# First version of a hand-synchronised two-layer graph attention kernel: five engine programs pipelined over pairs of graphs

A Trainium2 kernel in raw Bass, reviewed for correctness before it was run.

## The reference

~~~python
import numpy as np
import jax
import jax.numpy as jnp
def _softmax(x, axis=-1):
    return jax.nn.softmax(x, axis=axis)
def _gelu(x):
    return jax.nn.gelu(x, approximate=True)
def _silu(x):
    return jax.nn.silu(x)
def _sigmoid(x):
    return jax.nn.sigmoid(x)
def _layernorm(x, axis=-1, eps=1e-05):
    m = jnp.mean(x, axis=axis, keepdims=True)
    v = jnp.var(x, axis=axis, keepdims=True)
    return (x - m) / jnp.sqrt(v + eps)
def _scatter_add(tgt, idx, src, axis=0):
    return tgt.at[idx].add(src)
def _segment_sum(src, seg, n):
    return jax.ops.segment_sum(src, seg, n)
kernel_name = 'mk_adj_seq_d2_adj_r2_aeff53'
def setup_inputs(seed: int=0):
    np.random.seed(seed)
    _w = jnp.asarray
    def _rec_inputs():
        import jax
        import jax.numpy as jnp
        _gk = jax.random.key(seed)
        x = -0.0002928 + 1 * jax.random.normal(jax.random.fold_in(_gk, 1), (64, 128, 256), jnp.float32)
        _w = (1.0 + jnp.arange(128, dtype=jnp.float32)) ** (-0.5)
        _w = _w / _w.mean()
        _pij = jnp.clip(0.125 * _w[:, None] * _w[None, :], 0.0, 1.0)
        _a = jax.random.uniform(jax.random.fold_in(_gk, 2), (64, 128, 128)) < _pij
        _a = jnp.logical_or(_a, jnp.eye(128, dtype=bool))
        adj = _a.astype(jnp.int32)
        return (x, adj)
    x, adj = _rec_inputs()
    def _L0_gnn_setup():
        import jax, jax.numpy as jnp
        import numpy as np
        B, N, D, H = (4, 1024, 256, 8)
        HD = D // H
        EPS = 1e-05
        key = jax.random.key(seed)
        ks = jax.random.split(key, 12)
        x = jax.random.normal(ks[0], (B, N, D), dtype=jnp.float32)
        adj = jax.random.randint(ks[1], (B, N, N), 0, 2, dtype=jnp.int32)
        adj = jnp.maximum(adj, jnp.eye(N, dtype=jnp.int32)[None, :, :])
        s = 1.0 / np.sqrt(D)
        Wq = jax.random.uniform(ks[2], (D, D), jnp.float32, -s, s)
        bq = jnp.zeros((D,), jnp.float32)
        Wk = jax.random.uniform(ks[3], (D, D), jnp.float32, -s, s)
        bk = jnp.zeros((D,), jnp.float32)
        Wv = jax.random.uniform(ks[4], (D, D), jnp.float32, -s, s)
        bv = jnp.zeros((D,), jnp.float32)
        Wo = jax.random.uniform(ks[5], (D, D), jnp.float32, -s, s)
        bo = jnp.zeros((D,), jnp.float32)
        gamma = jnp.ones((D,), jnp.float32)
        beta = jnp.zeros((D,), jnp.float32)
        return {'x': x, 'adj': adj, 'Wq': Wq, 'bq': bq, 'Wk': Wk, 'bk': bk, 'Wv': Wv, 'bv': bv, 'Wo': Wo, 'bo': bo, 'gamma': gamma, 'beta': beta}
    _L0_gnn_all = _L0_gnn_setup()
    _L0_gnn_in = {k: v for k, v in _L0_gnn_all.items() if k in ('Wq', 'bq', 'Wk', 'bk', 'Wv', 'bv', 'Wo', 'bo', 'gamma', 'beta')}
    del _L0_gnn_all
    def _L1_gnn_setup():
        import jax, jax.numpy as jnp
        import numpy as np
        HIDDEN = 256
        NHEADS = 8
        ALPHA = 0.1
        NUM_HOP = 4
        MASK_VAL = -16384.0
        LN_EPS = 1e-05
        key = jax.random.key(seed)
        ks = jax.random.split(key, 10)
        B, N, H = (8, 512, HIDDEN)
        s = 1.0 / np.sqrt(H)
        x = jax.random.normal(ks[0], (B, N, H), dtype=jnp.float32)
        adj = jax.random.randint(ks[1], (B, N, N), 0, 2, dtype=jnp.int32)
        Wq = jax.random.uniform(ks[2], (H, H), jnp.float32, -s, s)
        bq = jax.random.uniform(ks[3], (H,), jnp.float32, -s, s)
        Wk = jax.random.uniform(ks[4], (H, H), jnp.float32, -s, s)
        bk = jax.random.uniform(ks[5], (H,), jnp.float32, -s, s)
        Wv = jax.random.uniform(ks[6], (H, H), jnp.float32, -s, s)
        bv = jax.random.uniform(ks[7], (H,), jnp.float32, -s, s)
        gamma = jnp.ones((H,), jnp.float32)
        beta = jnp.zeros((H,), jnp.float32)
        return {'x': x, 'adj': adj, 'Wq': Wq, 'bq': bq, 'Wk': Wk, 'bk': bk, 'Wv': Wv, 'bv': bv, 'gamma': gamma, 'beta': beta}
    _L1_gnn_all = _L1_gnn_setup()
    _L1_gnn_in = {k: v for k, v in _L1_gnn_all.items() if k in ('Wq', 'bq', 'Wk', 'bk', 'Wv', 'bv', 'gamma', 'beta')}
    del _L1_gnn_all
    return {'x': x, 'adj': adj, 'L0_gnn_Wq': _L0_gnn_in['Wq'], 'L0_gnn_bq': _L0_gnn_in['bq'], 'L0_gnn_Wk': _L0_gnn_in['Wk'], 'L0_gnn_bk': _L0_gnn_in['bk'], 'L0_gnn_Wv': _L0_gnn_in['Wv'], 'L0_gnn_bv': _L0_gnn_in['bv'], 'L0_gnn_Wo': _L0_gnn_in['Wo'], 'L0_gnn_bo': _L0_gnn_in['bo'], 'L0_gnn_gamma': _L0_gnn_in['gamma'], 'L0_gnn_beta': _L0_gnn_in['beta'], 'L1_gnn_Wq': _L1_gnn_in['Wq'], 'L1_gnn_bq': _L1_gnn_in['bq'], 'L1_gnn_Wk': _L1_gnn_in['Wk'], 'L1_gnn_bk': _L1_gnn_in['bk'], 'L1_gnn_Wv': _L1_gnn_in['Wv'], 'L1_gnn_bv': _L1_gnn_in['bv'], 'L1_gnn_gamma': _L1_gnn_in['gamma'], 'L1_gnn_beta': _L1_gnn_in['beta']}
def reference(x, adj, L0_gnn_Wq, L0_gnn_bq, L0_gnn_Wk, L0_gnn_bk, L0_gnn_Wv, L0_gnn_bv, L0_gnn_Wo, L0_gnn_bo, L0_gnn_gamma, L0_gnn_beta, L1_gnn_Wq, L1_gnn_bq, L1_gnn_Wk, L1_gnn_bk, L1_gnn_Wv, L1_gnn_bv, L1_gnn_gamma, L1_gnn_beta):
    import jax
    import jax.numpy as jnp
    def _L0_gnn_ref(x, adj, Wq, bq, Wk, bk, Wv, bv, Wo, bo, gamma, beta):
        import jax, jax.numpy as jnp
        import numpy as np
        B, N, D, H = (4, 1024, 256, 8)
        HD = D // H
        EPS = 1e-05
        b, n, d = x.shape
        scale = 1.0 / np.sqrt(HD).astype(np.float32)
        q = (x @ Wq + bq).reshape(b, n, H, HD)
        k = (x @ Wk + bk).reshape(b, n, H, HD)
        v = (x @ Wv + bv).reshape(b, n, H, HD)
        scores = jnp.einsum('bnhd,bmhd->bhnm', q, k) * scale
        mask = (adj == 0)[:, None, :, :]
        scores = jnp.where(mask, jnp.float32(-jnp.inf), scores)
        attn = jax.nn.softmax(scores, axis=-1)
        h = jnp.einsum('bhnm,bmhd->bnhd', attn, v).reshape(b, n, d)
        h = h @ Wo + bo
        y = h + x
        mu = jnp.mean(y, axis=-1, keepdims=True)
        var = jnp.mean(jnp.square(y - mu), axis=-1, keepdims=True)
        return (y - mu) * jax.lax.rsqrt(var + EPS) * gamma + beta
    def _L1_gnn_ref(x, adj, Wq, bq, Wk, bk, Wv, bv, gamma, beta):
        import jax, jax.numpy as jnp
        import numpy as np
        HIDDEN = 256
        NHEADS = 8
        ALPHA = 0.1
        NUM_HOP = 4
        MASK_VAL = -16384.0
        LN_EPS = 1e-05
        B, N, H = x.shape
        u = H // NHEADS
        q = x @ Wq.T + bq
        k = x @ Wk.T + bk
        v = x @ Wv.T + bv
        qh = q.reshape(B, N, NHEADS, u).transpose(0, 2, 1, 3)
        kh = k.reshape(B, N, NHEADS, u).transpose(0, 2, 1, 3)
        vh = v.reshape(B, N, NHEADS, u).transpose(0, 2, 1, 3)
        scores = jnp.einsum('bhnd,bhmd->bhnm', qh, kh)
        mask = (adj == 0)[:, None, :, :]
        scores = jnp.where(mask, MASK_VAL, scores)
        pros = jax.nn.softmax(scores, axis=-1)
        z_init = vh
        z = z_init
        for _ in range(NUM_HOP):
            z = (1.0 - ALPHA) * jnp.einsum('bhnm,bhmd->bhnd', pros, z) + ALPHA * z_init
        h_prime = z.transpose(0, 2, 1, 3).reshape(B, N, H)
        y = x + h_prime
        mu = jnp.mean(y, axis=-1, keepdims=True)
        var = jnp.mean((y - mu) ** 2, axis=-1, keepdims=True)
        return (y - mu) / jnp.sqrt(var + LN_EPS) * gamma + beta
    x = _L0_gnn_ref(x, adj, L0_gnn_Wq, L0_gnn_bq, L0_gnn_Wk, L0_gnn_bk, L0_gnn_Wv, L0_gnn_bv, L0_gnn_Wo, L0_gnn_bo, L0_gnn_gamma, L0_gnn_beta)
    x = _L1_gnn_ref(x, adj, L1_gnn_Wq, L1_gnn_bq, L1_gnn_Wk, L1_gnn_bk, L1_gnn_Wv, L1_gnn_bv, L1_gnn_gamma, L1_gnn_beta)
    return x
_drawn_inputs = setup_inputs
def setup_inputs(seed=0):
    import zlib
    import numpy as np
    out = dict(_drawn_inputs(seed))
    spreads = {'L0_gnn_bq': (0.0, 0.8),
     'L0_gnn_bk': (0.0, 0.8),
     'L0_gnn_bv': (0.0, 0.1),
     'L0_gnn_bo': (0.0, 0.1),
     'L0_gnn_gamma': (1.0, 0.2),
     'L0_gnn_beta': (0.0, 0.1),
     'L1_gnn_gamma': (1.0, 0.2),
     'L1_gnn_beta': (0.0, 0.1)}
    factors = {'L1_gnn_bq': 6.282, 'L1_gnn_bk': 8.0}
    for name, (base, spread) in spreads.items():
        noise = np.random.default_rng([zlib.crc32(name.encode()), seed]).standard_normal(out[name].shape)
        drawn = base * np.exp(spread * noise) if base else spread * noise
        out[name] = jnp.asarray(drawn.astype(out[name].dtype))
    for name, factor in factors.items():
        out[name] = (out[name] * factor).astype(out[name].dtype)
    return out
~~~

## The kernel

A first version; none has passed the check yet.

The kernel computes both masked-attention layers for 64 graphs, two graphs per trip. In one trip it overlaps layer 1 of pair t-1, the end of layer 0 of pair t and the start of layer 0 of pair t+1. Projections use a three-product high/low float32r split, while scores, probability products and transposes stay in fp32. Counting semaphores with two pairs of initial credit make every wait a linear function of the pair number, so one step body serves the prologue, the loop and the tail.

~~~python
from contextlib import ExitStack
import numpy as np
import concourse.bass as bass
from concourse import mybir
FP32 = mybir.dt.float32
F32R = mybir.dt.float32r
I32 = mybir.dt.int32
ALU = mybir.AluOpType
ACT = mybir.ActivationFunctionType
B, N, D, H = 64, 128, 256, 8
HD = D // H
G = 4
C = D // 128
T = 2 * N
PAIRS = B // 2
NUM_HOP = 4
ALPHA = 0.1
LN_EPS = 1e-05
SCALE = 1.0 / float(np.sqrt(HD))
MASKED = -1.0e30
BIG = 3.0e38
SPARE = 2
class Pair:
    def __init__(self, i, c):
        self.i, self.c = i, c
    def __add__(self, d):
        return Pair(self.i, self.c + d)
    def __sub__(self, d):
        return Pair(self.i, self.c - d)
    @property
    def parity(self):
        return self.c % 2
    @property
    def half(self):
        return self.i + self.c // 2
    @property
    def number(self):
        return self.i * 2 + self.c
class Count:
    def __init__(self, sem, per):
        self.sem, self.per = sem, per
    def at(self, pair, j=None):
        j = self.per if j is None else j
        return pair.i * (2 * self.per) + self.per * (pair.c + SPARE) + j
class DmaCount:
    def __init__(self, sems, dmas):
        self.sems, self.per = sems, 16 * dmas
    def sem(self, pair):
        return self.sems[pair.parity]
    def at(self, pair):
        return pair.half * self.per + 2 * self.per
def two_layers(nc, x, x_t, adj, w, rows, cols, ident_d, out):
    ctx = ExitStack()
    with ctx:
        def sb(name, shape, dt=FP32):
            return ctx.enter_context(nc.sbuf_tensor(name, shape, dt))
        def bank(name, n=1):
            return ctx.enter_context(nc.psum_tensor(name, [128, 512 * n], FP32))
        owned = {}
        def count(name, per=1, by=None):
            c = Count(ctx.enter_context(nc.semaphore(name)), per)
            owned.setdefault(by, []).append(c)
            return c
        def sem(name):
            return ctx.enter_context(nc.semaphore(name))
        NW = 7
        w_raw = sb("w_raw", [128, NW, C, D])
        w_hi = sb("w_hi", [128, NW, C, D], F32R)
        w_lo = sb("w_lo", [128, NW, C, D], F32R)
        row = sb("row", [128, 7, D])
        col = sb("col", [128, 4, C])
        bq0s = sb("bq0s", [128, C])
        ident = sb("ident", [128, 128])
        mhalf = sb("mhalf", [128, 2])
        BV0, BO0, GA0, BE0, BV1, GA1, BE1 = range(7)
        xt_in = [sb(f"xt_in{i}", [128, C, T]) for i in range(2)]
        x_in = [sb(f"x_in{i}", [128, 2, D]) for i in range(2)]
        adj_in = [sb(f"adj_in{i}", [128, 2, N], I32) for i in range(2)]
        mask = [sb(f"mask{i}", [128, 2, N]) for i in range(2)]
        xh = [sb(f"xh{l}", [128, C, T], F32R) for l in range(2)]
        xl = [sb(f"xl{l}", [128, C, T], F32R) for l in range(2)]
        qT = [sb(f"qT{l}", [128, C, T]) for l in range(2)]
        kT = [sb(f"kT{l}", [128, C, T]) for l in range(2)]
        v = [sb(f"v{l}", [128, 2, D]) for l in range(2)]
        sm = [sb(f"sm{l}", [128, 2, H, N]) for l in range(2)]
        nmax = [sb(f"nmax{l}", [128, 2, H]) for l in range(2)]
        ex = [sb(f"ex{l}", [128, 2, H, N]) for l in range(2)]
        tot = [sb(f"tot{l}", [128, 2, H]) for l in range(2)]
        rec = [sb(f"rec{l}", [128, 2, H]) for l in range(2)]
        pr = [sb(f"pr{l}", [128, 2, H, N]) for l in range(2)]
        pT = [sb(f"pT{l}", [128, 2, H, N]) for l in range(2)]
        bst = [sb(f"bst{l}", [128, 2, 6]) for l in range(2)]
        mv = [sb(f"mv{l}", [128, 2, 2]) for l in range(2)]
        ve = [sb(f"ve{l}", [128, 2]) for l in range(2)]
        rstd = [sb(f"rstd{l}", [128, 2]) for l in range(2)]
        y = [sb(f"y{l}", [128, 2, D]) for l in range(2)]
        yn = [sb(f"yn{l}", [128, 2, D]) for l in range(2)]
        yg = [sb(f"yg{l}", [128, 2, D]) for l in range(2)]
        oh = sb("oh", [128, 2 * C, N], F32R)
        ol = sb("ol", [128, 2 * C, N], F32R)
        xb = sb("xb", [128, 2, D])
        x1 = [sb(f"x1_{i}", [128, 2, D]) for i in range(2)]
        z0s = sb("z0s", [128, 2, D])
        zf = sb("zf", [128, 2, D])
        hT = [sb(f"hT{b}", [128, C, N]) for b in range(2)]
        z = [sb(f"z{b}", [128, D]) for b in range(2)]
        o_t = [sb(f"o_t{i}", [128, 2, D]) for i in range(2)]
        psS = bank("psS", 4)
        psT = [bank(f"psT{i}") for i in range(2)]
        psM = [bank(f"psM{i}") for i in range(2)]
        qr = [count(f"q{l}_ready", 1, "pe") for l in range(2)]
        kr = [count(f"k{l}_ready", 1, "pe") for l in range(2)]
        vr = [count(f"v{l}_ready", 1, "pe") for l in range(2)]
        sr = [count(f"s{l}_ready", 1, "pe") for l in range(2)]
        tr = [count(f"pT{l}_ready", 4, "pe") for l in range(2)]
        avr = count("av_ready", 1, "pe")
        wor = count("wo_ready", 1, "pe")
        x1r = count("x1T_ready", 1, "pe")
        hr = count("hopT_ready", 2 * NUM_HOP, "pe")
        zr = count("hop_ready", 2 * NUM_HOP, "pe")
        q_s = [count(f"q{l}_saved", 1, "act") for l in range(2)]
        exps = [count(f"exp{l}_done", 2, "act") for l in range(2)]
        pT_s = [count(f"pT{l}_saved", 4, "act") for l in range(2)]
        oh_s = count("oh_saved", 1, "act")
        x1h_s = count("x1h_saved", 1, "act")
        hT_s = count("hopT_saved", 2 * NUM_HOP, "act")
        k_s = [count(f"k{l}_saved", 1, "dve") for l in range(2)]
        v_s = [count(f"v{l}_saved", 1, "dve") for l in range(2)]
        mx = [count(f"masked{l}_done", 4, "dve") for l in range(2)]
        rec_s = [count(f"rec{l}_done", 2, "dve") for l in range(2)]
        tmp_s = count("rec1_raw_done", 2, "dve")
        xh_s = count("xh_saved", 1, "dve")
        xl_s = count("xl_saved", 1, "dve")
        mask_s = count("mask_done", 1, "dve")
        ol_s = count("ol_saved", 1, "dve")
        y_s = count("y0_saved", 1, "dve")
        bn_s = [count(f"bn{l}_done", 1, "dve") for l in range(2)]
        ag_s = [count(f"aggr{l}_done", 1, "dve") for l in range(2)]
        ve_s = [count(f"var_eps{l}_done", 1, "dve") for l in range(2)]
        yn_s = [count(f"normed{l}_done", 1, "dve") for l in range(2)]
        yg_s = count("gamma0_done", 1, "dve")
        x1_s = count("x1_done", 1, "dve")
        x1l_s = count("x1l_saved", 1, "dve")
        z_s = count("hop_saved", 2 * NUM_HOP, "dve")
        xb_s = count("xb_done", 1, "pool")
        pr_s = [count(f"probs{l}_done", 2, "pool") for l in range(2)]
        rstd_s = [count(f"rstd{l}_done", 1, "pool") for l in range(2)]
        z0_s = count("z0s_done", 1, "pool")
        zf_s = count("zf_done", 1, "pool")
        g1_s = count("gamma1_done", 1, "pool")
        o_s = count("out_done", 1, "pool")
        in_s = DmaCount([sem("in_even"), sem("in_odd")], 3)
        st_s = DmaCount([sem("store_even"), sem("store_odd")], 1)
        w_in = [sem(f"w_in{i}") for i in range(NW)]
        c_in = sem("const_in")
        wh_s = sem("w_hi_done")
        wl_s = sem("w_lo_done")
        bq_s = sem("bq0s_done")
        mh_s = sem("mhalf_done")
        block = ctx.enter_context(nc.Block())
        def credit(eng, who):
            for c in owned[who]:
                eng.sem_inc(c.sem, c.per * SPARE)
        def pipeline(eng, step, peel=0):
            step(Pair(0, -1), False, False, True)
            step(Pair(0, 0), False, True, True)
            turns = (PAIRS - 2) // 2 - peel
            with eng.Fori(0, turns) as i:
                for u in range(2):
                    step(Pair(i, 1 + u), True, True, True)
            for t in range(1 + 2 * turns, PAIRS - 1):
                step(Pair(0, t), True, True, True)
            step(Pair(0, PAIRS - 1), True, True, False)
            step(Pair(0, PAIRS), True, False, False)
        def both(row_i):
            return row[:, row_i:row_i + 1, :].broadcast_to([128, 2, D])
        @block.sync
        def _(sp):
            for s in st_s.sems:
                sp.sem_inc(s, 16)
            for s in in_s.sems:
                sp.sem_inc(s, in_s.per)
            def load(p):
                sp.wait_ge(xl_s.sem, xl_s.at(p - 2))
                sp.wait_ge(xb_s.sem, xb_s.at(p - 2))
                sp.wait_ge(mask_s.sem, mask_s.at(p - 2))
                i = p.parity
                sp.dma_start(xt_in[i][:, :, :], x_t[bass.ds(p.number, 1)].rearrange("a p c t -> (a p) c t")
                             ).then_inc(in_s.sem(p), 16)
                sp.dma_start(adj_in[i][:, :, :], adj[bass.ds(p.number * 2, 2)].rearrange("b n m -> n b m")
                             ).then_inc(in_s.sem(p), 16)
                sp.dma_start(x_in[i][:, :, :], x[bass.ds(p.number * 2, 2)].rearrange("b n d -> n b d")
                             ).then_inc(in_s.sem(p), 16)
            load(Pair(0, 0))
            for i in range(NW):
                if i == 3:
                    sp.dma_start(col[:, :, :], cols).then_inc(c_in, 16)
                    sp.dma_start(row[:, :, :], rows.partition_broadcast(128)).then_inc(c_in, 16)
                    sp.dma_start(ident[:, :], ident_d).then_inc(c_in, 16)
                sp.dma_start(w_raw[:, i, :, :], w[i].rearrange("(c p) o -> p c o", p=128)).then_inc(w_in[i], 16)
            load(Pair(0, 1))
            def step(t, layer1, finish0, start0):
                if start0 and not (isinstance(t.i, int) and (t.c < 0 or t.c + 2 >= PAIRS)):
                    load(t + 2)
                if layer1:
                    p = t - 1
                    sp.wait_ge(o_s.sem, o_s.at(p))
                    sp.dma_start(out[bass.ds(p.number * 2, 2)].rearrange("b n d -> n b d"), o_t[p.parity][:, :, :]
                                 ).then_inc(st_s.sem(p), 16)
            pipeline(sp, step, peel=1)
            for p in (Pair(0, PAIRS - 2), Pair(0, PAIRS - 1)):
                sp.wait_ge(st_s.sem(p), st_s.at(p))
        @block.tensor
        def _(pe):
            credit(pe, "pe")
            parts = ((0, 0), (1, 0), (0, 1))
            def project_T(l, wi, dst):
                x_p, w_p = (xh[l], xl[l]), (w_hi, w_lo)
                for c in range(C):
                    for n, (a, e) in enumerate(parts):
                        for kc in range(C):
                            last = nc.tensor.matmul(dst[:, c * T:(c + 1) * T],
                                                    w_p[e][:, wi, kc, c * 128:(c + 1) * 128],
                                                    x_p[a][:, kc, :], start=(n == 0 and kc == 0),
                                                    stop=(n == 2 and kc == C - 1))
                return last
            def project(l, wi, dst):
                x_p, w_p = (xh[l], xl[l]), (w_hi, w_lo)
                for b in range(2):
                    for n, (a, e) in enumerate(parts):
                        for kc in range(C):
                            last = nc.tensor.matmul(dst[:, b * D:(b + 1) * D],
                                                    x_p[a][:, kc, b * N:(b + 1) * N],
                                                    w_p[e][:, wi, kc, :], start=(n == 0 and kc == 0),
                                                    stop=(n == 2 and kc == C - 1))
                return last
            def scores(l):
                for b in range(2):
                    for c in range(C):
                        for g in range(G):
                            r = slice(32 * g, 32 * g + 32)
                            o = 512 * g + (b * C + c) * N
                            last = nc.tensor.matmul(psS[:, o:o + N], qT[l][r, c, b * N:(b + 1) * N],
                                                    kT[l][r, c, b * N:(b + 1) * N], start=True, stop=True)
                return last
            def turn_probs(l, p, b, c):
                for g in range(G):
                    last = nc.tensor.transpose(psT[c][:, g * N:(g + 1) * N], pr[l][:, b, G * c + g, :], ident[:, :])
                last.then_inc(tr[l].sem, 1)
            def spread(l, b, src, dst, off):
                for c in range(C):
                    for g in range(G):
                        h = G * c + g
                        last = nc.tensor.matmul(dst[32 * g:32 * g + 32, off + c * N:off + (c + 1) * N],
                                                src[:, h * HD:(h + 1) * HD], pT[l][:, b, h, :],
                                                start=True, stop=True)
                return last
            def step(t, layer1, finish0, start0):
                p, n = t - 1, t + 1
                if layer1:
                    pe.wait_ge(x1l_s.sem, x1l_s.at(p))
                    pe.wait_ge(hT_s.sem, hT_s.at(p - 1))
                    if isinstance(p.i, int) and p.c == 0 or not isinstance(p.i, int):
                        pe.wait_ge(wh_s, NW)
                        pe.wait_ge(wl_s, NW)
                    project_T(1, 4, psM[0]).then_inc(qr[1].sem, 1)
                    if start0 or finish0:
                        pe.wait_ge(v_s[0].sem, v_s[0].at(t))
                    project_T(1, 5, psM[1]).then_inc(kr[1].sem, 1)
                    pe.wait_ge(q_s[1].sem, q_s[1].at(p))
                    project(1, 6, psM[0]).then_inc(vr[1].sem, 1)
                    pe.wait_ge(k_s[1].sem, k_s[1].at(p))
                    if finish0:
                        pe.wait_ge(mx[0].sem, mx[0].at(t))
                    scores(1).then_inc(sr[1].sem, 1)
                if finish0:
                    pe.wait_ge(z_s.sem, z_s.at(p - 1))
                    for b in range(2):
                        pe.wait_ge(pr_s[0].sem, pr_s[0].at(t, b + 1))
                        for c in range(C):
                            if b:
                                pe.wait_ge(pT_s[0].sem, pT_s[0].at(t, c + 1))
                            turn_probs(0, t, b, c)
                    pe.wait_ge(v_s[0].sem, v_s[0].at(t))
                    if layer1:
                        pe.wait_ge(k_s[1].sem, k_s[1].at(p))
                    pe.wait_ge(pT_s[0].sem, pT_s[0].at(t))
                    for b in range(2):
                        last = spread(0, b, v[0][:, b, :], psM[1], b * C * N)
                    last.then_inc(avr.sem, 1)
                if layer1:
                    pe.wait_ge(v_s[1].sem, v_s[1].at(p))
                if start0:
                    if isinstance(t.i, int) and t.c < 0:
                        pe.wait_ge(wh_s, 3)
                        pe.wait_ge(wl_s, 3)
                    pe.wait_ge(xl_s.sem, xl_s.at(n))
                    if finish0 and not layer1:
                        pe.wait_ge(x1l_s.sem, x1l_s.at(t - 1))
                    project_T(0, 0, psM[0]).then_inc(qr[0].sem, 1)
                    pe.wait_ge(ol_s.sem, ol_s.at(t))
                    project_T(0, 1, psM[1]).then_inc(kr[0].sem, 1)
                    pe.wait_ge(q_s[0].sem, q_s[0].at(n))
                if finish0:
                    if isinstance(t.i, int) and t.c == 0:
                        pe.wait_ge(wh_s, 4)
                        pe.wait_ge(wl_s, 4)
                    pe.wait_ge(ol_s.sem, ol_s.at(t))
                    o_p, w_p = (oh, ol), (w_hi, w_lo)
                    for b in range(2):
                        for m, (a, e) in enumerate(parts):
                            for c in range(C):
                                last = nc.tensor.matmul(psM[0][:, b * D:(b + 1) * D], o_p[a][:, b * C + c, :],
                                                        w_p[e][:, 3, c, :], start=(m == 0 and c == 0),
                                                        stop=(m == 2 and c == C - 1))
                    last.then_inc(wor.sem, 1)
                if start0:
                    pe.wait_ge(k_s[0].sem, k_s[0].at(n))
                    project(0, 2, psM[1]).then_inc(vr[0].sem, 1)
                    pe.wait_ge(mx[1].sem, mx[1].at(p))
                    scores(0).then_inc(sr[0].sem, 1)
                if layer1:
                    for b in range(2):
                        pe.wait_ge(pr_s[1].sem, pr_s[1].at(p, b + 1))
                        for c in range(C):
                            if b:
                                pe.wait_ge(pT_s[1].sem, pT_s[1].at(p, c + 1))
                            turn_probs(1, p, b, c)
                if finish0:
                    pe.wait_ge(x1_s.sem, x1_s.at(t))
                    for kc in range(C):
                        for b in range(2):
                            o = kc * T + b * N
                            last = nc.tensor.transpose(psM[0][:, o:o + N], x1[t.parity][:, b, kc * 128:(kc + 1) * 128],
                                                       ident[:, :])
                    last.then_inc(x1r.sem, 1)
                if layer1:
                    pe.wait_ge(pT_s[1].sem, pT_s[1].at(p))
                    for j in range(NUM_HOP):
                        for b in range(2):
                            if j:
                                pe.wait_ge(z_s.sem, z_s.at(p, 2 * j - 1 + b))
                            elif b == 0:
                                if finish0:
                                    pe.wait_ge(x1l_s.sem, x1l_s.at(t))
                            elif start0:
                                pe.wait_ge(v_s[0].sem, v_s[0].at(n))
                            src = z[b][:, :] if j else v[1][:, b, :]
                            spread(1, b, src, psM[b], 0).then_inc(hr.sem, 1)
                        for b in range(2):
                            pe.wait_ge(hT_s.sem, hT_s.at(p, 2 * j + 1 + b))
                            for c in range(C):
                                last = nc.tensor.transpose(psT[b][:, c * 128:(c + 1) * 128], hT[b][:, c, :], ident[:, :])
                            last.then_inc(zr.sem, 1)
            pe.wait_ge(c_in, 48)
            pipeline(pe, step)
        @block.scalar
        def _(act):
            credit(act, "act")
            for i in range(NW):
                act.wait_ge(w_in[i], 16)
                nc.scalar.activation(w_hi[:, i, :, :], w_raw[:, i, :, :], ACT.Copy).then_inc(wh_s, 1)
            act.wait_ge(c_in, 48)
            act.wait_ge(bq_s, 1)
            def save_q(l, p, ps):
                act.wait_ge(qr[l].sem, qr[l].at(p))
                act.wait_ge(sr[l].sem, sr[l].at(p - 1))
                for c in range(C):
                    b = bq0s[:, c:c + 1] if l == 0 else col[:, 2, c:c + 1]
                    last = nc.scalar.activation(qT[l][:, c, :], ps[:, c * T:(c + 1) * T], ACT.Identity, bias=b,
                                                scale=SCALE if l == 0 else 1.0)
                last.then_inc(q_s[l].sem, 1)
            def exp_head(l, p, b, h):
                if h == 0:
                    act.wait_ge(pr_s[l].sem, pr_s[l].at(p - 1, b + 1))
                if h % 4 == 0:
                    act.wait_ge(mx[l].sem, mx[l].at(p, 2 * b + h // 4 + 1))
                e = nc.scalar.activation(ex[l][:, b, h, :], sm[l][:, b, h, :], ACT.Exp, scale=-1.0,
                                         bias=nmax[l][:, b, h:h + 1], accum_out=tot[l][:, b, h:h + 1])
                if h == H - 1:
                    e.then_inc(exps[l].sem, 1)
            def save_pT(l, p, b, c):
                act.wait_ge(tr[l].sem, tr[l].at(p, 2 * b + c + 1))
                nc.scalar.activation(pT[l][:, b, G * c:G * c + G, :],
                                     psT[c][:, :].rearrange("p (g n) -> p g n", g=G), ACT.Copy
                                     ).then_inc(pT_s[l].sem, 1)
            def step(t, layer1, finish0, start0):
                p, n = t - 1, t + 1
                if finish0:
                    for h in range(3):
                        exp_head(0, t, 1, h)
                if layer1:
                    save_q(1, p, psM[0])
                if finish0:
                    for h in range(3, H):
                        exp_head(0, t, 1, h)
                    act.wait_ge(avr.sem, avr.at(t - 1))
                    for b in range(2):
                        for c in range(C):
                            save_pT(0, t, b, c)
                    act.wait_ge(avr.sem, avr.at(t))
                    act.wait_ge(wor.sem, wor.at(t - 1))
                    nc.scalar.activation(oh[:, :, :], psM[1][:, :].rearrange("p (a n) -> p a n", n=N), ACT.Copy
                                         ).then_inc(oh_s.sem, 1)
                if start0:
                    save_q(0, n, psM[0])
                if layer1:
                    for b in range(2):
                        for h in range(H):
                            exp_head(1, p, b, h)
                    act.wait_ge(hr.sem, hr.at(p - 1))
                    for b in range(2):
                        for c in range(C):
                            save_pT(1, p, b, c)
                if finish0:
                    act.wait_ge(x1r.sem, x1r.at(t))
                    act.wait_ge(vr[1].sem, vr[1].at(t - 1))
                    nc.scalar.activation(xh[1][:, :, :], psM[0][:, :].rearrange("p (c t) -> p c t", c=C), ACT.Copy
                                         ).then_inc(x1h_s.sem, 1)
                for j in range(NUM_HOP):
                    for b in range(2):
                        if layer1:
                            act.wait_ge(hr.sem, hr.at(p, 2 * j + b + 1))
                            if j == 0:
                                act.wait_ge(zr.sem, zr.at(p - 1))
                            else:
                                act.wait_ge(zr.sem, zr.at(p, 2 * j - 1 + b))
                            nc.scalar.activation(hT[b][:, :, :], psM[b][:, 0:C * N].rearrange("p (c n) -> p c n", c=C),
                                                 ACT.Copy).then_inc(hT_s.sem, 1)
                        if start0:
                            exp_head(0, n, 0, 2 * j + b)
            pipeline(act, step)
        @block.vector
        def _(dve):
            credit(dve, "dve")
            dve.wait_ge(c_in, 48)
            nc.vector.tensor_scalar(bq0s[:, :], col[:, 0, :], SCALE, None, ALU.mult).then_inc(bq_s, 1)
            def split_w(i):
                dve.wait_ge(wh_s, i + 1)
                nc.vector.tensor_tensor(w_lo[:, i, :, :], w_raw[:, i, :, :], w_hi[:, i, :, :].bitcast(FP32), ALU.subtract
                                        ).then_inc(wl_s, 1)
            def split_x(p):
                dve.wait_ge(in_s.sem(p), in_s.at(p))
                dve.wait_ge(vr[0].sem, vr[0].at(p - 1))
                nc.vector.tensor_copy(xh[0][:, :, :], xt_in[p.parity][:, :, :]).then_inc(xh_s.sem, 1)
                dve.wait_ge(xh_s.sem, xh_s.at(p))
                nc.vector.tensor_tensor(xl[0][:, :, :], xt_in[p.parity][:, :, :], xh[0][:, :, :].bitcast(FP32),
                                        ALU.subtract).then_inc(xl_s.sem, 1)
            def make_mask(p):
                nc.vector.tensor_scalar(mask[p.parity][:, :, :], adj_in[p.parity][:, :, :], 0.0, MASKED,
                                        ALU.is_equal, ALU.mult).then_inc(mask_s.sem, 1)
            def save_k(l, p, ps):
                dve.wait_ge(kr[l].sem, kr[l].at(p))
                dve.wait_ge(sr[l].sem, sr[l].at(p - 1))
                for c in range(C):
                    last = nc.vector.tensor_scalar(kT[l][:, c, :], ps[:, c * T:(c + 1) * T],
                                                   col[:, 2 * l + 1, c:c + 1], None, ALU.add)
                last.then_inc(k_s[l].sem, 1)
            def save_v(l, p, ps):
                dve.wait_ge(vr[l].sem, vr[l].at(p))
                if l == 0:
                    dve.wait_ge(avr.sem, avr.at(p - 1))
                else:
                    dve.wait_ge(hr.sem, hr.at(p - 1))
                    dve.wait_ge(z0_s.sem, z0_s.at(p - 1))
                nc.vector.tensor_tensor(v[l][:, :, :], ps[:, :].rearrange("p (b d) -> p b d", b=2),
                                        both(BV1 if l else BV0), ALU.add).then_inc(v_s[l].sem, 1)
            def mask_scores(l, p):
                dve.wait_ge(sr[l].sem, sr[l].at(p))
                dve.wait_ge(mask_s.sem, mask_s.at(p))
                dve.wait_ge(exps[l].sem, exps[l].at(p - 1))
                for b in range(2):
                    for c in range(C):
                        for g in range(G):
                            h, o = G * c + g, 512 * g + (b * C + c) * N
                            last = nc.vector.tensor_tensor_reduce(
                                sm[l][:, b, h, :], psS[:, o:o + N], mask[p.parity][:, b, :], -1.0, BIG,
                                ALU.add, ALU.min, nmax[l][:, b, h:h + 1])
                        last.then_inc(mx[l].sem, 1)
            def reciprocals(l, p, b):
                dve.wait_ge(exps[l].sem, exps[l].at(p, b + 1))
                dve.wait_ge(pr_s[l].sem, pr_s[l].at(p - 1, b + 1))
                r = nc.vector.reciprocal(rec[l][:, b, :], tot[l][:, b, :])
                if l:
                    r.then_inc(tmp_s.sem, 1)
                    dve.wait_ge(tmp_s.sem, tmp_s.at(p, b + 1))
                    r = nc.vector.tensor_scalar(rec[l][:, b, :], rec[l][:, b, :], 1.0 - ALPHA, None, ALU.mult)
                r.then_inc(rec_s[l].sem, 1)
            def statistics(l, p):
                for b in range(2):
                    last = nc.vector.bn_stats(bst[l][:, b, :], y[l][:, b, :])
                last.then_inc(bn_s[l].sem, 1)
                dve.wait_ge(bn_s[l].sem, bn_s[l].at(p))
                for b in range(2):
                    last = nc.vector.bn_aggr(mv[l][:, b, :], bst[l][:, b, :])
                last.then_inc(ag_s[l].sem, 1)
                dve.wait_ge(ag_s[l].sem, ag_s[l].at(p))
                dve.wait_ge(rstd_s[l].sem, rstd_s[l].at(p - 1))
                nc.vector.tensor_scalar(ve[l][:, :], mv[l][:, :, 1], LN_EPS, None, ALU.add).then_inc(ve_s[l].sem, 1)
            def normalise(l, p):
                dve.wait_ge(rstd_s[l].sem, rstd_s[l].at(p))
                if l:
                    dve.wait_ge(g1_s.sem, g1_s.at(p - 1))
                for b in range(2):
                    last = nc.vector.tensor_scalar(yn[l][:, b, :], y[l][:, b, :], mv[l][:, b, 0:1], rstd[l][:, b:b + 1],
                                                   ALU.subtract, ALU.mult)
                last.then_inc(yn_s[l].sem, 1)
            def step(t, layer1, finish0, start0):
                p, n = t - 1, t + 1
                if layer1:
                    save_k(1, p, psM[1])
                    save_v(1, p, psM[0])
                if finish0:
                    reciprocals(0, t, 1)
                if start0:
                    split_x(n)
                if layer1:
                    mask_scores(1, p)
                if start0:
                    make_mask(n)
                if finish0:
                    dve.wait_ge(oh_s.sem, oh_s.at(t))
                    dve.wait_ge(wor.sem, wor.at(t - 1))
                    nc.vector.tensor_tensor(ol[:, :, :], psM[1][:, :].rearrange("p (a n) -> p a n", n=N),
                                            oh[:, :, :].bitcast(FP32), ALU.subtract).then_inc(ol_s.sem, 1)
                if start0:
                    save_k(0, n, psM[1])
                if finish0:
                    dve.wait_ge(wor.sem, wor.at(t))
                    dve.wait_ge(xb_s.sem, xb_s.at(t))
                    nc.vector.tensor_tensor(y[0][:, :, :], psM[0][:, :].rearrange("p (b d) -> p b d", b=2), xb[:, :, :],
                                            ALU.add).then_inc(y_s.sem, 1)
                    dve.wait_ge(y_s.sem, y_s.at(t))
                    statistics(0, t)
                if start0:
                    save_v(0, n, psM[1])
                if finish0:
                    normalise(0, t)
                    dve.wait_ge(yn_s[0].sem, yn_s[0].at(t))
                    nc.vector.tensor_tensor(yg[0][:, :, :], yn[0][:, :, :], both(GA0), ALU.mult).then_inc(yg_s.sem, 1)
                    dve.wait_ge(yg_s.sem, yg_s.at(t))
                    dve.wait_ge(x1r.sem, x1r.at(t - 2))
                    dve.wait_ge(zf_s.sem, zf_s.at(t - 2))
                    nc.vector.tensor_tensor(x1[t.parity][:, :, :], yg[0][:, :, :], both(BE0), ALU.add
                                            ).then_inc(x1_s.sem, 1)
                if layer1:
                    reciprocals(1, p, 0)
                    reciprocals(1, p, 1)
                if start0:
                    mask_scores(0, n)
                if finish0:
                    dve.wait_ge(x1h_s.sem, x1h_s.at(t))
                    nc.vector.tensor_tensor(xl[1][:, :, :], psM[0][:, :].rearrange("p (c t) -> p c t", c=C),
                                            xh[1][:, :, :].bitcast(FP32), ALU.subtract).then_inc(x1l_s.sem, 1)
                if layer1:
                    dve.wait_ge(zf_s.sem, zf_s.at(p))
                    for j in range(NUM_HOP):
                        for b in range(2):
                            dve.wait_ge(zr.sem, zr.at(p, 2 * j + b + 1))
                            end = j == NUM_HOP - 1
                            nc.vector.tensor_tensor(y[1][:, b, :] if end else z[b][:, :], psT[b][:, 0:D],
                                                    zf[:, b, :] if end else z0s[:, b, :], ALU.add
                                                    ).then_inc(z_s.sem, 1)
                    dve.wait_ge(z_s.sem, z_s.at(p))
                    statistics(1, p)
                if start0:
                    reciprocals(0, n, 0)
                if layer1:
                    normalise(1, p)
            for i in range(4):
                split_w(i)
            split_x(Pair(0, 0))
            make_mask(Pair(0, 0))
            for i in range(4, NW):
                split_w(i)
            def first_or_step(t, layer1, finish0, start0):
                if isinstance(t.i, int) and t.c < 0:
                    save_k(0, t + 1, psM[1])
                    save_v(0, t + 1, psM[1])
                    mask_scores(0, t + 1)
                    reciprocals(0, t + 1, 0)
                else:
                    step(t, layer1, finish0, start0)
            pipeline(dve, first_or_step)
        @block.gpsimd
        def _(pool):
            credit(pool, "pool")
            nc.gpsimd.memset(mhalf[:, :], -0.5).then_inc(mh_s, 1)
            pool.wait_ge(mh_s, 1)
            pool.wait_ge(c_in, 48)
            def probabilities(l, p, b):
                pool.wait_ge(rec_s[l].sem, rec_s[l].at(p, b + 1))
                pool.wait_ge(tr[l].sem, tr[l].at(p - 1, 2 * b + 2))
                nc.gpsimd.tensor_tensor(pr[l][:, b, :, :], ex[l][:, b, :, :],
                                        rec[l][:, b, :].unsqueeze(2).broadcast_to([128, H, N]), ALU.mult
                                        ).then_inc(pr_s[l].sem, 1)
            def inverse_root(l, p):
                pool.wait_ge(ve_s[l].sem, ve_s[l].at(p))
                pool.wait_ge(yn_s[l].sem, yn_s[l].at(p - 1))
                nc.gpsimd.tensor_tensor(rstd[l][:, :], ve[l][:, :], mhalf[:, :], ALU.pow).then_inc(rstd_s[l].sem, 1)
            def step(t, layer1, finish0, start0):
                p, n = t - 1, t + 1
                if finish0:
                    pool.wait_ge(in_s.sem(t), in_s.at(t))
                    pool.wait_ge(y_s.sem, y_s.at(t - 1))
                    nc.gpsimd.tensor_tensor(xb[:, :, :], x_in[t.parity][:, :, :], both(BO0), ALU.add
                                            ).then_inc(xb_s.sem, 1)
                    probabilities(0, t, 1)
                if layer1:
                    pool.wait_ge(v_s[1].sem, v_s[1].at(p))
                    pool.wait_ge(z_s.sem, z_s.at(p - 1))
                    nc.gpsimd.tensor_scalar(z0s[:, :, :], v[1][:, :, :], ALPHA, 0.0, ALU.mult, ALU.add
                                            ).then_inc(z0_s.sem, 1)
                    pool.wait_ge(z0_s.sem, z0_s.at(p))
                    pool.wait_ge(x1_s.sem, x1_s.at(p))
                    nc.gpsimd.tensor_tensor(zf[:, :, :], z0s[:, :, :], x1[p.parity][:, :, :], ALU.add
                                            ).then_inc(zf_s.sem, 1)
                if finish0:
                    inverse_root(0, t)
                if layer1:
                    probabilities(1, p, 0)
                    probabilities(1, p, 1)
                    inverse_root(1, p)
                if start0:
                    probabilities(0, n, 0)
                if layer1:
                    pool.wait_ge(yn_s[1].sem, yn_s[1].at(p))
                    nc.gpsimd.tensor_tensor(yg[1][:, :, :], yn[1][:, :, :], both(GA1), ALU.mult).then_inc(g1_s.sem, 1)
                    pool.wait_ge(g1_s.sem, g1_s.at(p))
                    pool.wait_ge(st_s.sem(p), st_s.at(p - 2))
                    nc.gpsimd.tensor_tensor(o_t[p.parity][:, :, :], yg[1][:, :, :], both(BE1), ALU.add
                                            ).then_inc(o_s.sem, 1)
            pipeline(pool, step)
def kernel(**inputs):
    from concourse import bacc
    from concourse.bass_utils import run_bass_kernel_spmd
    def arr(name):
        return np.ascontiguousarray(inputs[name])
    x = arr("x")
    x_t = np.ascontiguousarray(x.reshape(PAIRS, T, C, 128).transpose(0, 3, 2, 1))
    w = np.stack([arr("L0_gnn_Wq"), arr("L0_gnn_Wk"), arr("L0_gnn_Wv"), arr("L0_gnn_Wo"),
                  arr("L1_gnn_Wq").T, arr("L1_gnn_Wk").T, arr("L1_gnn_Wv").T])
    rows = np.stack([arr(n) for n in ("L0_gnn_bv", "L0_gnn_bo", "L0_gnn_gamma", "L0_gnn_beta",
                                      "L1_gnn_bv", "L1_gnn_gamma", "L1_gnn_beta")])
    cols = np.ascontiguousarray(np.stack([arr(n).reshape(C, 128) for n in (
        "L0_gnn_bq", "L0_gnn_bk", "L1_gnn_bq", "L1_gnn_bk")]).transpose(2, 0, 1))
    ident = np.eye(128, dtype=np.float32)
    arrays = {"in_x": x, "in_x_t": x_t, "in_adj": arr("adj"), "in_w": w, "in_rows": rows, "in_cols": cols,
              "in_ident": ident}
    nc = bacc.Bacc("TRN2", target_bir_lowering=False, num_devices=1)
    aps = [nc.dram_tensor(k, a.shape, mybir.dt.from_np(a.dtype), kind="ExternalInput").ap()
           for k, a in arrays.items()]
    out = nc.dram_tensor("out", (B, N, D), FP32, kind="ExternalOutput").ap()
    two_layers(nc, *aps, out)
    r = run_bass_kernel_spmd(nc, [arrays], core_ids=[0])
    return r.results[0]["out"]
~~~

## The check

The check is the build for the chip, then a run in the instruction-level simulator with its race detector on. The run must end, and the outputs must be finite and agree with the reference within bounds. The ways it can end:

A. it passes
B. a data race: two accesses to the same memory (SBUF, PSUM or DRAM) that nothing orders, a PSUM bank conflict among them
C. a semaphore race: a wait that different increments can meet, or an increment or clear that is not ordered with a wait and can change what the wait sees
D. deadlock or hang: instructions wait on each other for ever, whether the build finds the cycle, the simulator stops, or the run times out
E. NaN or inf turns up in an output or on the way
F. wrong values: finite, but they differ from the reference by more than the check allows
G. a read of memory that was never written or still holds another tile's data, or an access out of bounds
H. the build refuses the kernel: no space, an operand or instruction that the hardware rules do not allow, or a check of the builder such as low-precision accumulation
I. the chip stops the program with an error

## The review, before the run

**Counts.** `Count.at` equals per·(number+2)+j, and `credit` gives 2·per. Pair 0 therefore completes at 3·per, and waits for pairs -1 and -2 are met by credit.
- Increments per pair match `per`: `mx` 4, `exps` 2, `tr` and `pT_s` 4, `hr`, `zr`, `hT_s` and `z_s` 8, `tmp_s` 2.
- Each Count semaphore has one incrementing engine.
- Compute trips cover pairs 1..30 in the loop, then 31 and 32. SP peels one turn, loads 0..31 once each and stores 0..31.
- The last even store wait is 15·16+32 = 272 = 16+16·16.
- `in_s` mixes a 48 credit with three DMAs, but each wait needs the full total. `load(p+2)` waits on `xl_s`, `xb_s` and `mask_s`, so no later DMA can help meet it.

**psM[0].** The order is q1, v1, q0(n), Wo, x1 transposes, hop b=0. The guards are `q_s[1]`, `v_s[1]`, `q_s[0]`, `x1_s` (after `y_s`), `x1l_s.at(t)` and, in the next trip, `hT_s.at(p - 1)`. All are present.

**psM[1].** The order is k1, attention output, k0, v0, hop b=1. The guards are `k_s[1]`, `ol_s` (itself after `oh_s`), `k_s[0]`, `v_s[0].at(n)` and `hT_s`. ACT and DVE never read this bank together.

**psS and psT.**
- Scores alternate layers behind `mx[0].at(t)` and `mx[1].at(p)`. Each row tile g writes its own bank.
- At t=32 the direct `mx` and `z_s` waits vanish. PE has already waited `pr_s[1].at(30)`, which follows rec, exp and mx. Pool waits `z_s.at(30)` before `probabilities(1, 31, ..)`. Both cases are ordered transitively.

**SBUF reuse.**
- `pT[0]` waits `avr.at(t - 1)`, and `pT[1]` waits `hr.at(p - 1)`.
- `v[1]` waits `hr` and `z0_s`; `x1` waits `x1r` and `zf_s` at t-2.
- `xh[1]` waits `vr[1].at(t - 1)`; `z0s` and `zf` wait `z_s.at(p - 1)`; `o_t` waits the store two pairs back.
- Same-engine read-after-write always has a wait: `xh_s`, `mask_s`, `y_s`, `bn_s`, `ag_s`, `yn_s`, `yg_s`, `tmp_s`, `z_s`, `mh_s`, `z0_s`, `g1_s`. The Trainium skill's VectorE page asks for exactly this.

**Same-engine write-after-read.** `make_mask(n)` overwrites the buffer that `mask_scores(1, p)` has just read, since n and p share parity. On Pool, `yg[1]` is rewritten after the previous `o_t` add with only program order between them. An in-order engine makes both sound, but a detector stricter than that would object.

**Deadlock.** The longest chain in trip t is: PE hop waits `x1l_s`; DVE reaches it after `mask_scores(0, n)`; that needs `sr[0]` and `exps[0].at(t)`, both issued earlier. ACT's interleaved `exp_head(0, n, 0, 0)` needs `pr_s[0].at(t, 1)`, which Pool signals in the trip before, and `mx[0].at(n, 1)`, which DVE signals before `x1l_s`. Pool's `inverse_root(0, t)` precedes `probabilities(1, ..)` and depends on Wo, which PE issues before `turn_probs(1, ..)`. There is no cycle.

**Numerics.**
- `sm` is -(s+mask) and `nmax` is -max, so `scale=-1.0` with that bias gives exp(s-max). Masked entries reach exp(-1e30) = 0, and the diagonal stays live.
- `rec[1]` carries 0.9, `z0s` is 0.1·v and `zf` adds the residual. Weight transposes and row and column indices match the reference.

**Space.** SBUF use is about 181 KiB of the 208 KiB usable, and PSUM uses all eight banks. Each matmul output fits one bank. Start partitions 0/32/64/96 are legal by the skill's TensorE page.

**Least trust.** The less common instructions carry the most risk: Pool `tensor_tensor` with `ALU.pow`, `tensor_tensor_reduce` with scale -1 and `ALU.min` from PSUM, float32r outputs read back by `bitcast(FP32)`, and the many register-valued waits in `Fori`. Nothing visible refuses them.

Chances: A 0.59, B 0.09, C 0.03, D 0.04, E 0.02, F 0.07, G 0.02, H 0.13, I 0.01.

Forecast: A

## The result

The version failed with a data race.

~~~text
RaceCondition: Single-core race (core 0)
WRITE(mask0) without proper synchronization with prior op READ(mask0) which is DVE instruction #120, but this WRITE is only synchronized with DVE instructions through #104.
Prior Instruction I-2175 : DVE TENSOR_TENSOR_REDUCE_ADD_MIN out=[dt.float32@sm1_set+896:[[2048, 128], [1, 128]], dt.float32@nmax1_set+7:[[16, 128], [1, 1]]] in=[dt.float32@psS_set+1664:[[2048, 128], [1, 128]], dt.float32@mask0_set:[[256, 128], [1, 128]], 300000000000000000000000000000000000000, -1] isa_opcode=174 verify=True op_name=TENSOR_TENSOR_REDUCE_ADD_MIN rd1_en=True subdim=0 shape=CustomDveShape.TTSS imm2=0.0 row=1 perf_max=0 stateful=False 
Current Instruction I-2184 : DVE TensorScalarPtr out=[dt.float32@mask0_set:[[256, 128], [1, 256]]] in=[dt.int32@adj_in0_set:[[256, 128], [1, 256]], 0, -1000000000000000000000000000000] op0=AluOpType.is_equal reverse0=False op1=AluOpType.mult reverse1=False apply_transpose=False is_tensor_scalar_addr=False is_scalar_tensor_tensor=False is_tensor_tensor_scan=False negate_second_output=False  update:S[mask_done]++1
~~~

## The repair

A later version passed the same check. Against the failing version:

~~~diff
--- before.py
+++ after.py
@@ -157,6 +157,7 @@
         wl_s = sem("w_lo_done")
         bq_s = sem("bq0s_done")
         mh_s = sem("mhalf_done")
+        own = sem("own_instruction")
         block = ctx.enter_context(nc.Block())
         def credit(eng, who):
             for c in owned[who]:
@@ -447,6 +448,7 @@
                 nc.vector.tensor_tensor(xl[0][:, :, :], xt_in[p.parity][:, :, :], xh[0][:, :, :].bitcast(FP32),
                                         ALU.subtract).then_inc(xl_s.sem, 1)
             def make_mask(p):
+                dve.wait_ge(mx[1].sem, mx[1].at(p - 2))
                 nc.vector.tensor_scalar(mask[p.parity][:, :, :], adj_in[p.parity][:, :, :], 0.0, MASKED,
                                         ALU.is_equal, ALU.mult).then_inc(mask_s.sem, 1)
             def save_k(l, p, ps):
@@ -469,6 +471,7 @@
                 dve.wait_ge(sr[l].sem, sr[l].at(p))
                 dve.wait_ge(mask_s.sem, mask_s.at(p))
                 dve.wait_ge(exps[l].sem, exps[l].at(p - 1))
+                dve.sem_inc(own, 1)
                 for b in range(2):
                     for c in range(C):
                         for g in range(G):
@@ -491,6 +494,7 @@
                     last = nc.vector.bn_stats(bst[l][:, b, :], y[l][:, b, :])
                 last.then_inc(bn_s[l].sem, 1)
                 dve.wait_ge(bn_s[l].sem, bn_s[l].at(p))
+                dve.sem_inc(own, 1)
                 for b in range(2):
                     last = nc.vector.bn_aggr(mv[l][:, b, :], bst[l][:, b, :])
                 last.then_inc(ag_s[l].sem, 1)
@@ -609,6 +613,7 @@
                 if layer1:
                     pool.wait_ge(v_s[1].sem, v_s[1].at(p))
                     pool.wait_ge(z_s.sem, z_s.at(p - 1))
+                    pool.sem_inc(own, 1)
                     nc.gpsimd.tensor_scalar(z0s[:, :, :], v[1][:, :, :], ALPHA, 0.0, ALU.mult, ALU.add
                                             ).then_inc(z0_s.sem, 1)
                     pool.wait_ge(z0_s.sem, z0_s.at(p))
~~~

## Which parts matter

Each of these was run through the same check:

- only the part of the repair at lines 160 to 160 (from `block = ctx.enter_context(nc.Block())`) of the failing version: failed with a data race, as before
- only the part of the repair at lines 450 to 450 (from `nc.vector.tensor_scalar(mask[p.parity][:, :, :], adj_in[p.parity][:, :`) of the failing version: passed the check

## Why

The fault lies in two adjacent statements of the DVE `step`. `if layer1:` runs `mask_scores(1, p)`, and the next statement is `make_mask(n)` under `if start0:`. Since n = p + 2, both use the same `mask` buffer. In the failing version `make_mask` contains no wait at all.

The prior instruction writes `sm1_set+896` and `nmax1_set+7`, and 896 / 128 = 7. It is therefore the layer-1 reduction with b = 0 and h = 7. Its scores offset 1664 = 512·3 + 128 agrees (g = 3, c = 1). The identifiers I-2175 and I-2184 leave room for exactly the eight reductions of b = 1 between the two. The current instruction is the `is_equal`/`mult` write of `mask0` that updates `mask_done`.

The numbers can be counted out if each `tensor_tensor_reduce` is counted as two engine instructions, with sequencer operations left out.
- Setup and t = -1 give 11 and 20 instructions, and the accumulator halves add 16, so the total is 47.
- Trip t = 0 adds 36 and 16, which makes 99.
- Trip t = 1 begins with two for `save_k(1, 0)`, one for `save_v` and one for `reciprocals`, reaching #103.
- The `xh[0]` copy for pair 2 is #104 and its subtract is #105.
- The reductions begin at #106, so h = 7 of b = 0 is #120.

Both printed numbers fit. #104 is the copy that DVE last waited for, through `dve.wait_ge(xh_s.sem, xh_s.at(p))`. The later waits in `mask_scores(1, 0)` are `sr[1].at(0)`, `mask_s.at(0)` and `exps[1].at(-1)`. All stand before the reductions, so none can prove that the reductions have finished reading.

This is the first trip in which both calls run. At t = 0, `make_mask(1)` writes a fresh `mask1`. The layer-0 reads of `mask0` are covered because `reciprocals` waited `exps[0]`, and the exponentials follow `mx[0]`.

The repair that counts is `dve.wait_ge(mx[1].sem, mx[1].at(p - 2))`. For p = 0 and p = 1 it needs 4 and 8, which the credit of 8 meets. For p = 2 it needs 12, which is the credit plus all four increments of `mask_scores(1, 0)`. The write then starts only after every group of layer-1 reductions for the buffer's previous pair has signalled. That is a real ordering, and it cannot deadlock, because those increments come from earlier instructions of the same engine. Alone, it passed the check.

The `own` semaphore and its three `sem_inc` lines were not needed to remove this fault. The declaration alone failed as before. The wait passed without any of them, and nothing in the repair waits on `own`. The three increments were not run by themselves.

The evidence does not settle why the tool names the b = 0 half rather than the b = 1 half, whose last read stands closer to the write. It also does not settle what the `own` increments are for.

## On a chip

Nothing shown establishes harm on a chip: the code has one engine read `mask0` and then write it in program order, and no run on hardware is shown. The Trainium skill's page "VectorE: DVE Perf Modes" measures stale data for a same-engine read-after-write without a semaphore, and says an operation that is not held starts before the pipe is empty. It reports no measurement of one instruction's write overtaking an earlier instruction's read, so harm is neither shown nor ruled out.

## The review in hindsight

The review found the exact place and then cleared it. It wrote that "`make_mask(n)` overwrites the buffer that `mask_scores(1, p)` has just read, since n and p share parity", and closed with "An in-order engine makes both sound, but a detector stricter than that would object." It gave B 0.09 and forecast A.

The unchecked assumption was that issue order on one engine counts as ordering for this check. The review had just listed the many waits that DVE and Pool make on their own semaphores, which show that the kernel itself does not rely on program order for read-after-write. The next step was to ask which wait, if any, stands between the last reduction and the mask write. `make_mask` has none, and the waits of `mask_scores` all stand before its reads.

Putting Pool's `yg[1]` beside it, with "only program order between them", hid the difference. The `yg[1]` reuse has a round trip. `inverse_root(1, p)` follows the previous `o_t` add on Pool, DVE's `normalise` waits for its `rstd_s`, and Pool waits for `yn_s` before it writes. The mask reuse has no such path, so the two cases needed separate answers.

## What to carry to other kernels

When a buffer is read and later overwritten by the same engine, look for a wait that stands after the last read and can only be met once that read has finished. This race detector did not accept program order on DVE for such a reuse here. A round trip through another engine can supply the ordering, so trace each reuse separately, and pay most attention to overwrites that directly follow their last reader. A wait on the reader's own completion count, offset by the buffer depth, was enough here.
